# A change to a kernel

A Trainium2 kernel in Tile. Each change is traced through the code before it is run; then its result is given, and at the end why.

## The inputs

From the reference program:

~~~python
kernel_name = 'mk_adj_resnorm_d2_adj_512_70ba11'
def setup_inputs(seed: int = 0):
    np.random.seed(seed)
    _w = jnp.asarray
    def _rec_inputs():
        import jax
        import jax.numpy as jnp
        _gk = jax.random.key(seed)
        x = -0.0005207 + 1.001 * jax.random.normal(jax.random.fold_in(_gk, 1), (64, 256, 512), jnp.float32)
        _a = jax.random.bernoulli(jax.random.fold_in(_gk, 2), 0.0625, (64, 256, 256))
        _a = jnp.logical_or(_a, jnp.eye(256, dtype=bool))
        _af = _a.astype(jnp.float32)
        adj = _af
        _nm = jnp.ones((64, 256), dtype=bool)
        nodemask = _nm
        return x, adj, nodemask
    x, adj, nodemask = _rec_inputs()
    def _L0_gnn_setup():
        import jax, jax.numpy as jnp
        import numpy as np
        N = 4096
        F_IN = 512
        UNITS = 64
        HEADS = 8
        NEG_BIG = -10000000000.0
        key = jax.random.key(seed)
        ks = jax.random.split(key, 7)
        X = jax.random.normal(ks[0], (1, N, F_IN), dtype=jnp.float32)
        A = (jax.random.uniform(ks[1], (1, N, N)) < 0.008).astype(jnp.float32)
        A = jnp.maximum(A, jnp.eye(N, dtype=jnp.float32)[None])
        glorot = lambda k, shp: jax.random.uniform(k, shp, jnp.float32, -1.0, 1.0) * jnp.sqrt(6.0 / (shp[-2] + shp[-1]))
        W = glorot(ks[2], (HEADS, F_IN, UNITS))
        b = jnp.zeros((HEADS, UNITS), dtype=jnp.float32)
        a_self = glorot(ks[3], (HEADS, UNITS, 1))[..., 0]
        a_neigh = glorot(ks[4], (HEADS, UNITS, 1))[..., 0]
        return {'X': X, 'A': A, 'W': W, 'b': b, 'a_self': a_self, 'a_neigh': a_neigh}
    _L0_gnn_all = _L0_gnn_setup()
    _L0_gnn_in = {k: v for k, v in _L0_gnn_all.items() if k in ('W', 'b', 'a_self', 'a_neigh', )}
    del _L0_gnn_all
    def _L1_gnn_setup():
        import jax, jax.numpy as jnp
        import numpy as np
        HEADS = 8
        DIM_HEAD = 64
        LA = 0.33
        LD = 0.33
        LG = 0.33
        key = jax.random.key(seed)
        ks = jax.random.split(key, 6)
        B, N, D = (4, 1024, 512)
        inner = HEADS * DIM_HEAD
        x = jax.random.normal(ks[0], (B, N, D), jnp.float32)
        mask = jax.random.uniform(ks[1], (B, N)) < 0.9
        adjacency_mat = (jax.random.uniform(ks[2], (B, N, N)) < 0.05).astype(jnp.float32)
        distance_mat = jax.random.uniform(ks[3], (B, N, N), jnp.float32) * 5.0
        W_qkv = jax.random.normal(ks[4], (D, inner * 3), jnp.float32) * 0.02
        W_out = jax.random.normal(ks[5], (inner, D), jnp.float32) * 0.02
        b_out = jnp.zeros((D,), jnp.float32)
        return {'x': x, 'mask': mask, 'adjacency_mat': adjacency_mat, 'distance_mat': distance_mat, 'W_qkv': W_qkv, 'W_out': W_out, 'b_out': b_out}
    _L1_gnn_all = _L1_gnn_setup()
    _L1_gnn_in = {k: v for k, v in _L1_gnn_all.items() if k in ('W_qkv', 'W_out', 'b_out', )}
    del _L1_gnn_all
    return {
        "x": x,
        "adj": adj,
        "nodemask": nodemask,
        "L0_gnn_W": _L0_gnn_in["W"],
        "L0_gnn_b": _L0_gnn_in["b"],
        "L0_gnn_a_self": _L0_gnn_in["a_self"],
        "L0_gnn_a_neigh": _L0_gnn_in["a_neigh"],
        "L1_gnn_W_qkv": _L1_gnn_in["W_qkv"],
        "L1_gnn_W_out": _L1_gnn_in["W_out"],
        "L1_gnn_b_out": _L1_gnn_in["b_out"],
    }
~~~

## The kernel

This version passes the check below. Parts that the changes do not touch are left out, as marked.

~~~python
from contextlib import ExitStack
import concourse.bass as bass
import concourse.tile as tile
from concourse import mybir
from concourse.masks import make_identity
from concourse._compat import with_exitstack
FT = mybir.dt.float32
BF = mybir.dt.bfloat16
U8 = mybir.dt.uint8
AF = mybir.ActivationFunctionType
ALU = mybir.AluOpType
AX = mybir.AxisListType
@with_exitstack
def kernel_body(
    ctx: ExitStack,
    tc: tile.TileContext,
    x: bass.AP,
    adj: bass.AP,
    nodemask: bass.AP,
    w0: bass.AP,
    b0: bass.AP,
    a_self: bass.AP,
# ... lines 23 to 27 left out
):
    nc = tc.nc
    P = 128
    NB, N, F = x.shape
    H, _, U = w0.shape
    T = N // P
    C = F // P
    HG = H // 2
    UA = U + 1
    UX = U + 2
    NEG = 1e10
    HIDE = 2.0**100
    TINY = 1e-30
    LA = 0.33
    L_BOTH = 0.33
    EPS = 1e-5
    consts = ctx.enter_context(tc.tile_pool(name="consts", bufs=1))
    io = ctx.enter_context(tc.tile_pool(name="io", bufs=3))
    work = ctx.enter_context(tc.tile_pool(name="work", bufs=2))
    small = ctx.enter_context(tc.tile_pool(name="small", bufs=4))
    dram = ctx.enter_context(
        tc.tile_pool(name="dram", bufs=3, space=bass.MemoryType.DRAM)
    )
    psum = ctx.enter_context(
        tc.tile_pool(name="psum", bufs=2, space=bass.MemoryType.PSUM)
    )
    def ps_tile(shape, name):
        return psum.tile(shape, FT, tag="mm", name=name, bufs=4)
    matmul = nc.tensor.matmul
    def transpose(dst, src):
        nc.tensor.transpose(dst, src, ident[: src.shape[0], : src.shape[0]])
    traced, last = set(), {}
    def in_order():
        new = []
        for ins in reversed(nc.cur_bb.bb.instructions):
            if ins.name in traced:
                break
            traced.add(ins.name)
            new.append(ins)
        for ins in reversed(new):
            if ins.engine in last:
                tc.add_manual_dep(
                    ins,
                    last[ins.engine],
                    mybir.DependencyInfo(
                        mybir.DependencyClass.NoSync, mybir.DependencyReason.DATA
                    ),
                    reason="order of the source",
                )
            last[ins.engine] = ins.name
    X, XB, ADJB, MROW = {}, {}, {}, {}
    B = 32
    Q = P // B
    def load_blocks(dst, src):
        for q in range(Q):
            nc.sync.dma_start(
                dst[q * B : (q + 1) * B],
                src.rearrange("(k r) (c q s) -> q r c k s", r=B, q=Q, s=B)[q],
            )
    def transpose_blocks(dst, src):
        nc.vector.transpose(
            dst.rearrange("p c n -> p (c n)"), src.rearrange("p c k s -> p (c k s)")
        )
    def load(b):
        XB[b] = io.tile([P, C, N // B, B], FT, tag="xb", name=f"xb_{b}", bufs=1)
        load_blocks(XB[b], x[b])
    def load_adj(b):
        ADJB[b] = io.tile([P, T, N // B, B], FT, tag="adj", name=f"adj_{b}", bufs=1)
        load_blocks(ADJB[b], adj[b])
        MROW[b] = io.tile([P, N], U8, tag="mask", name=f"mask_{b}", bufs=4)
        nc.sync.dma_start(MROW[b], nodemask[b].partition_broadcast(P))
    def load_rows(b):
        X[b] = io.tile([P, T, F], FT, tag="x", name=f"x_{b}", bufs=1)
        nc.sync.dma_start(X[b], x[b].rearrange("(t p) f -> p t f", p=P))
    mask_sb = io.tile([NB, N], U8, tag="mask", name="mask_sb", bufs=4)
    nc.sync.dma_start(mask_sb, nodemask)
    C2, F2 = C // 2, F // 2
    wf_sb = consts.tile([P, 7, C2, HG, UX], FT, name="wf_sb")
    wf12 = work.tile([P, C2, HG, UX], FT, tag="p", name="wf12", bufs=4)
    wf = [[wf_sb[:, 0], wf12], [wf_sb[:, 1], wf_sb[:, 2]]]
    a_bc = io.tile([P, 2, H, U], FT, tag="x1", name="a_bc", bufs=3)
    for k, a in enumerate((a_self, a_neigh)):
        nc.sync.dma_start(
            a_bc[:, k].rearrange("p h u -> p (h u)"),
            a.rearrange("h u -> (h u)").partition_broadcast(P),
        )
    for c in range(C):
        for g in range(2):
            nc.sync.dma_start(
                wf[c // C2][g][:, c % C2, :, :U],
                w0[g * HG : (g + 1) * HG, c * P : (c + 1) * P, :].rearrange("h p u -> p h u"),
            )
        if c == 1:
            load_rows(0)
    b0_bc = consts.tile([P, H, UX], FT, name="b0_bc")
# ... lines 123 to 127 left out
    wqk_sb = consts.tile([P, 7, C2, F], FT, name="wqk_sb")
    wv_sb = consts.tile([P, 7, C2, F2], FT, name="wv_sb")
    bo_bc = consts.tile([P, F], FT, name="bo_bc")
    wo_sb = consts.tile([P, C, F], FT, name="wo_sb")
    ident = consts.tile([P, P], FT, name="ident")
    make_identity(nc, ident)
    eps = consts.tile([P, 1], FT, name="eps")
    nc.vector.memset(eps, EPS)
    neg = consts.tile([P, 1], FT, name="neg")
    nc.vector.memset(neg, -NEG)
    ones = consts.tile([P, P // 4], FT, name="ones")
    nc.vector.memset(ones, 1.0 / LA)
    mhalf = consts.tile([P, T], FT, name="mhalf")
    nc.vector.memset(mhalf, -0.5)
    maskf = work.tile([NB, N], FT, tag="adjT", name="maskf", bufs=1)
# ... lines 143 to 146 left out
    hide = consts.tile([P, T, NB], FT, name="hide")
    nc.vector.tensor_scalar(hide, pm, -1.0, HIDE, op0=ALU.add, op1=ALU.mult)
    m33 = consts.tile([P, T, NB], FT, name="m33")
    nc.vector.tensor_scalar_mul(m33, pm, L_BOTH)
    maskz = work.tile([NB, N], FT, tag="far", name="maskz", bufs=1)
    nc.vector.transpose(maskz, maskf)
    rowmask = consts.tile([P, NB // B, N // B, B], FT, name="rowmask")
# ... lines 154 to 159 left out
    for c in range(C):
        for g in range(2):
            w = wf[c // C2][g][:, c % C2]
            prod = work.tile([P, 2, HG, U], FT, tag="pT", name=f"wa_{c}_{g}", bufs=4)
            nc.vector.tensor_mul(
                prod,
                w[:, :, :U].unsqueeze(1).to_broadcast([P, 2, HG, U]),
                a_bc[:, :, g * HG : (g + 1) * HG, :],
            )
            nc.vector.tensor_reduce(
                w[:, :, U:].rearrange("p h s -> p s h"), prod, AX.X, ALU.add
            )
    def right_factors(w, w12):
        w11, w21, w22, m1, m2, m3, m4 = (w[:, i] for i in range(7))
        nc.vector.tensor_add(m3, w22, w12)
        nc.vector.tensor_sub(m2, m3, w11)
        nc.vector.tensor_sub(m1, w11, w12)
        nc.vector.tensor_sub(m4, w21, m2)
    def load_weights1():
        wk1 = work.tile([P, C2, F], FT, tag="p", name="wk1", bufs=4)
        wv12 = work.tile([P, C2, F2], FT, tag="both", name="wv12", bufs=4)
        parts = w_qkv.rearrange("(k c p) (h s u) -> s k c p h u", k=2, p=P, s=3, u=U)
        def get(dst, s, k, heads=slice(0, H)):
            for c in range(C2):
                nc.sync.dma_start(
                    dst[:, c].rearrange("p (h u) -> p h u", u=U), parts[s, k, c][:, heads]
                )
        get(wqk_sb[:, 0], 0, 0)
        get(wqk_sb[:, 1], 0, 1)
        get(wk1, 1, 0)
        get(wqk_sb[:, 6], 1, 1)
        get(wv_sb[:, 0], 2, 0, slice(0, HG))
        get(wv12, 2, 0, slice(HG, H))
        get(wv_sb[:, 1], 2, 1, slice(0, HG))
        get(wv_sb[:, 2], 2, 1, slice(HG, H))
        nc.sync.dma_start(bo_bc, b_out.partition_broadcast(P))
        nc.sync.dma_start(wo_sb, w_out.rearrange("(c p) f -> p c f", p=P))
        def combine():
            q1, q2, s1, s2, s3, s4, k2 = (wqk_sb[:, i] for i in range(7))
            nc.vector.tensor_add(s1, wk1, k2)
            nc.vector.tensor_sub(s2, s1, q1)
            nc.vector.tensor_sub(s3, q1, wk1)
            nc.vector.tensor_sub(s4, q2, s2)
            right_factors(wv_sb, wv12)
        return combine
    k1, k2 = slice(0, C2), slice(C2, C)
    n1, n2 = slice(0, P), slice(P, N)
    def left_factors(sums, hT):
        t1, t2, t3, t4 = (sums[:, i] for i in range(4))
        nc.vector.tensor_sub(t1, hT[:, k1, n2], hT[:, k1, n1])
        nc.vector.tensor_sub(t2, hT[:, k2, n2], t1)
        nc.vector.tensor_sub(t3, hT[:, k2, n2], hT[:, k1, n2])
        nc.vector.tensor_sub(t4, hT[:, k2, n1], t2)
    BANK = dict(p1="chain", p6="chain", p7="chain", p4="chain", p2="alone", p5="pair", p3="pair")
    FIRST = ("p1", "p2", "p5")
    COPIES = dict(p1=11, p6=12, p7=22, p4=21)
    ADDED = {11: "alone", 22: "pair", 12: "pair"}
    def seven(name, shape, matmuls, out):
        banks = {}
        def product(p):
            if p in FIRST:
                banks[BANK[p]] = ps_tile(shape, f"{name}_{p}")
# ... lines 222 to 232 left out
            if p in COPIES:
                nc.scalar.copy(out[COPIES[p]], dst)
        def add(i):
            nc.vector.tensor_add(out[i], banks[ADDED[i]], out[i])
        return product, add
    def seven_rows(name, hT, sums, w, shape, out):
        left = dict(
            p1=hT[:, k1, n1],
            p2=hT[:, k2, n1],
            p6=sums[:, 1],
            p5=sums[:, 2],
            p7=sums[:, 0],
            p3=sums[:, 3],
            p4=hT[:, k2, n2],
        )
        right = dict(p1=0, p2=1, p6=4, p5=3, p7=5, p3=2, p4=6)
        return seven(
            name,
            shape,
            lambda p, d: [(d, left[p][:, c], w[:, right[p], c]) for c in range(C2)],
            out,
        )
    class LayerNorm:
        def __init__(self, src, b, what):
            self.src = src
            self.sums, self.nmean, self.rstd, self.shift = (
                small.tile([P, T], FT, tag=name, name=f"{name}_{what}_{b}")
                for name in ("sums", "nmean", "rstd", "shift")
            )
        def mean(self):
            nc.gpsimd.tensor_scalar_mul(self.nmean, self.sums, -1.0 / F)
        def squares(self):
            for t in range(T):
                junk = small.tile([P, F], BF, tag="junk", name="junk", bufs=1)
                nc.scalar.activation(
                    junk,
                    self.src[:, t, :],
                    AF.Square,
                    bias=self.nmean[:, t : t + 1],
                    accum_out=self.rstd[:, t : t + 1],
                )
            nc.gpsimd.tensor_scalar(
                self.rstd, self.rstd, 1.0 / F, EPS, op0=ALU.mult, op1=ALU.add
            )
            nc.gpsimd.tensor_tensor(self.rstd, self.rstd, mhalf, op=ALU.pow)
            nc.gpsimd.tensor_mul(self.shift, self.nmean, self.rstd)
        def apply(self):
            for t in range(T):
                nc.scalar.activation(
                    self.src[:, t, :],
                    self.src[:, t, :],
                    AF.Identity,
                    bias=self.shift[:, t : t + 1],
                    scale=self.rstd[:, t : t + 1],
                )
    V0, GB, CCOL, AT, CT = {}, {}, {}, {}, {}
    def proj0(b):
        xT = work.tile([P, C, N], FT, tag="xT", name=f"xT_{b}")
        xC = work.tile([P, 4, C2, P], FT, tag="xC", name=f"xC_{b}", bufs=1)
        V0[b] = work.tile([P, T, H, UX], FT, tag="v0", name=f"v0_{b}", bufs=1)
        GB[b] = work.tile([P, H, N + 1], FT, tag="gb", name=f"gb_{b}", bufs=1)
        CCOL[b] = small.tile([P, T, H], FT, tag="ccol", name=f"ccol_{b}", bufs=2)
        pa = work.tile([P, T, N], FT, tag="adjT", name=f"adjT_{b}", bufs=1)
        FAR = {}
        def far():
            AT[b] = work.tile([P, T, N], FT, tag="at", name=f"at_{b}", bufs=1)
            FAR[0] = work.tile([P, T, N], FT, tag="far", name=f"far_{b}", bufs=1)
            nc.scalar.activation(FAR[0], pa, AF.Exp, scale=-1.0)
            nc.scalar.activation(AT[b], pa, AF.Exp, bias=neg, scale=NEG)
            mrow = small.tile([P, N], FT, tag="mf", name=f"mf_{b}", bufs=1)
            nc.scalar.copy(mrow, MROW[b])
            FAR[1] = mrow
        def shared():
            mrow = FAR[1]
            CT[b] = work.tile([P, T, N], FT, tag="ct", name=f"ct_{b}", bufs=3)
# ... lines 308 to 317 left out
            even = work.tile([P, N], FT, tag="far", name=f"even_{b}", bufs=1)
# ... lines 319 to 323 left out
            )
        def from_rows():
            for t in range(T):
                pt = ps_tile([P, C, P], f"pt_{b}_{t}")
                for c in range(C):
                    transpose(pt[:, c, :], X[b][:, t, c * P : (c + 1) * P])
                nc.scalar.copy(xT[:, :, t * P : (t + 1) * P], pt)
        def rows():
# ... lines 332 to 335 left out
            grow = small.tile([H, N + 1], FT, tag="grow", name=f"grow_{b}", bufs=1)
            nb = small.tile([H, 1], FT, tag="nb", name=f"nb_{b}", bufs=2)
# ... lines 338 to 345 left out
            gs = dram.tile([H, N + 1], FT, tag="gs", name=f"gs_{b}")
            nc.sync.dma_start(gs, grow)
            nc.sync.dma_start(
                GB[b].rearrange("p h n -> p (h n)"),
                gs.rearrange("h n -> (h n)").partition_broadcast(P),
            )
        def columns():
            nd = small.tile([P, T, H], FT, tag="nd", name=f"nd_{b}", bufs=2)
            nc.vector.tensor_sub(
                nd,
                V0[b][:, :, :, U + 1],
                GB[b][:, :, N].unsqueeze(1).to_broadcast([P, T, H]),
            )
            nc.scalar.activation(CCOL[b], nd, AF.Exp, scale=0.8)
            nc.scalar.activation(V0[b][:, :, :, U], nd, AF.Exp, scale=0.2)
        def halves(t, g):
            return V0[b][:, t, g * HG : (g + 1) * HG]
        product, add = seven_rows(
            f"pf_{b}",
            xT,
            xC,
            wf_sb,
            [P, HG, UX],
            {10 * (t + 1) + g + 1: halves(t, g) for t in range(T) for g in range(2)},
        )
        def bias():
            nc.vector.tensor_add(
                V0[b], V0[b], b0_bc.unsqueeze(1).to_broadcast([P, T, H, UX])
            )
        def features(t):
            for g in range(2):
                pf = ps_tile([P, HG, UX], f"pf_{b}_{t}_{g}")
                for c in range(C):
                    matmul(
                        pf,
                        xT[:, c, t * P : (t + 1) * P],
                        wf[c // C2][g][:, c % C2],
                        start=(c == 0),
                        stop=(c == C - 1),
                    )
                nc.vector.tensor_add(halves(t, g), pf, b0_bc[:, g * HG : (g + 1) * HG])
        def scaled(h):
            for t in range(T):
                nc.scalar.activation(
                    V0[b][:, t, h, :U],
                    V0[b][:, t, h, :U],
                    AF.Copy,
                    scale=V0[b][:, t, h, U : U + 1],
                )
        def transposes():
            transpose_blocks(xT, XB[b])
            left_factors(xC, xT)
        return dict(
            xT=transposes,
            product=product,
            add=add,
            bias=bias,
# ... lines 403 to 411 left out
    X1, NORM = {}, {}
    def attend0(b):
        pT = {}
        def weights(h):
            pT[h] = work.tile([P, T, N], FT, tag="pT", name=f"pT_{b}_{h}", bufs=4)
            for j in range(T):
                nc.vector.scalar_tensor_tensor(
                    pT[h][:, j, :],
                    GB[b][:, h, :N],
                    CCOL[b][:, j, h : h + 1],
                    AT[b][:, j, :],
                    op0=ALU.max,
                    op1=ALU.mult,
                )
        AV = {}
        def product(g, t):
            if t == 0:
                AV[g] = psum.tile([P, T, F], FT, tag="sc", name=f"av0_{b}_{g}", bufs=2)
# ... lines 430 to 440 left out
        def norm0(g, t):
            if b not in X1:
                X1[b] = io.tile([P, T, F], FT, tag="x1", name=f"x1_{b}", bufs=3)
            av = AV[g][:, t, : HG * UA].rearrange("p (h u) -> p h u", u=UA)
            rec = small.tile([P, HG], FT, tag="rec", name=f"rec0_{b}_{g}_{t}")
            nc.vector.reciprocal(rec, av[:, :, U])
            s = slice(g * HG * U, (g + 1) * HG * U)
            nc.vector.tensor_mul(
                X1[b][:, t, s].rearrange("p (h u) -> p h u", u=U),
                av[:, :, :U],
                rec.unsqueeze(2).to_broadcast([P, HG, U]),
            )
        def end():
            ln = NORM["l0", b] = LayerNorm(X1[b], b, "l0")
            for t in range(T):
                nc.vector.scalar_tensor_tensor(
                    X1[b][:, t, :],
                    X1[b][:, t, :],
                    0.0,
                    X[b][:, t, :],
                    op0=ALU.max,
                    op1=ALU.add,
                    accum_out=ln.sums[:, t : t + 1],
                )
            ln.mean()
            X.pop(b)
        return dict(
# ... lines 468 to 471 left out
            squares=lambda: NORM["l0", b].squares(),
            norm=lambda: NORM.pop(("l0", b)).apply(),
        )
    QK, V1 = {}, {}
    def proj1(b):
        hT = work.tile([P, C, N], FT, tag="xT", name=f"hT_{b}")
        hC = work.tile([P, 4, C2, P], FT, tag="hC", name=f"hC_{b}", bufs=1)
        QK[b] = work.tile([P, HG, 2, N], FT, tag="qk", name=f"qk_{b}", bufs=1)
        V1[b] = work.tile([P, T, H, U], FT, tag="v1", name=f"v1_{b}")
        hb = io.tile([P, C, N // B, B], FT, tag="hb", name=f"hb_{b}", bufs=1)
        hs = dram.tile([N, F], FT, tag="hs", name=f"hs_{b}")
        right = dict(
            p1=hT[:, k1, n1],
            p2=hT[:, k2, n1],
            p6=hC[:, 1],
            p5=hC[:, 0],
            p7=hC[:, 2],
            p3=hT[:, k2, n2],
            p4=hC[:, 3],
        )
        left = dict(p1=0, p2=1, p6=3, p5=2, p7=4, p3=5, p4=6)
        qk, qk_add = seven(
            f"pq_{b}",
            [P, HG, P],
            lambda p, d: [
                (d[:, g, :], wqk_sb[:, left[p], c, g * P : (g + 1) * P], right[p][:, c])
                for g in range(HG)
                for c in range(C2)
            ],
            {
                10 * (s + 1) + t + 1: QK[b][:, :, s, t * P : (t + 1) * P]
                for s in range(2)
                for t in range(T)
            },
        )
        v, v_add = seven_rows(
            f"pv_{b}",
            hT,
            hC,
            wv_sb,
            [P, F2],
            {
                10 * (t + 1) + g + 1: V1[b][:, t, g * HG : (g + 1) * HG].rearrange(
                    "p h u -> p (h u)"
                )
                for t in range(T)
                for g in range(2)
            },
        )
        def rows_to_blocks():
            nc.sync.dma_start(hs.rearrange("(t p) f -> p t f", p=P), X1[b])
            load_blocks(hb, hs)
        def transposes():
            transpose_blocks(hT, hb)
            left_factors(hC, hT)
        return dict(
            blocks=rows_to_blocks,
            hT=transposes,
            qk=qk,
            qk_add=qk_add,
            values=v,
            v_add=v_add,
        )
    PROBS, REC = {}, {}
    def softmax1(b):
        PROBS[b] = [
            work.tile([P, 2, T, N], FT, tag="p", name=f"p_{b}_{g}", bufs=4)
            for g in range(HG)
        ]
        both = {}
        def scores(g):
            pz = psum.tile([P, 2, T, N], FT, tag="sc", name=f"pz_{b}_{g}", bufs=2)
# ... lines 544 to 562 left out
        def pairs(g):
            p = PROBS[b][g]
            both[g] = work.tile([P, 2, N], FT, tag="both", name=f"both_{b}_{g}", bufs=4)
            nc.vector.scalar_tensor_tensor(
                both[g], p[:, :, 0, :], TINY, p[:, :, 1, :], op0=ALU.add, op1=ALU.add
            )
        def sums(pd, g):
            for r in range(2):
                k = 2 * (g % 2) + r
                matmul(
                    pd[k * 32 : (k + 1) * 32, g // 2, :],
                    ones,
                    both[g][:, r, :],
                    start=True,
                    stop=True,
                    tile_position=(0, 32 * k),
                )
        PD = {}
        def row_sums():
            pd = ps_tile([P, 2, N], f"pd_{b}")
            for g in range(HG):
                sums(pd, g)
            PD[0] = pd
        def invert():
            K = 2 * N // B
            zd = work.tile([P, K, B], FT, tag="far", name=f"zd_{b}", bufs=1)
# ... lines 589 to 591 left out
            inv = small.tile([P, K], FT, tag="inv", name=f"inv_{b}", bufs=2)
# ... lines 593 to 599 left out
            rec = work.tile([P, 2, N], FT, tag="rec1", name=f"rec1_{b}", bufs=1)
# ... lines 601 to 603 left out
            REC[b] = work.tile([P, 4, 2, N], FT, tag="rb", name=f"rb_{b}", bufs=1)
            rs = dram.tile([4, 2, N], FT, tag="rs", name=f"rs_{b}")
# ... lines 606 to 611 left out
    def attend1(b):
        oT = work.tile([P, C, N], FT, tag="oT", name=f"oT_{b}", bufs=1)
        av = {}
        def weights(g):
            p, k = PROBS[b][g], 2 * (g % 2)
            nc.vector.tensor_mul(
                p,
                p,
                REC[b][:, k : k + 2, g // 2, :]
                .unsqueeze(2)
                .to_broadcast([P, 2, T, N]),
            )
            nc.vector.tensor_add(
                p, p, CT[b].unsqueeze(1).to_broadcast([P, 2, T, N])
            )
# ... lines 627 to 654 left out
        PO = {}
        def values_project(g):
# ... lines 657 to 667 left out
            if g == 0:
                PO[0] = psum.tile([P, T, F], FT, tag="sc", name=f"po_{b}", bufs=2)
            for t in range(T):
# ... lines 671 to 677 left out
                if g == C - 1:
                    sum_up(PO[0][:, t, :], t)
        def residual():
            nc.vector.tensor_add(
                X1[b], X1[b], bo_bc.unsqueeze(1).to_broadcast([P, T, F])
            )
        def project(t):
            po = ps_tile([P, F], f"po_{b}_{t}")
            for c in range(C):
                matmul(
                    po,
                    oT[:, c, t * P : (t + 1) * P],
                    wo_sb[:, c, :],
                    start=(c == 0),
                    stop=(c == C - 1),
                )
            sum_up(po, t)
        def store():
            NORM.pop(("l1", b)).apply()
            nc.sync.dma_start(out[b].rearrange("(t p) f -> p t f", p=P), X1[b])
# ... lines 698 to 707 left out
        proj0=proj0, attend0=attend0, proj1=proj1, softmax1=softmax1, attend1=attend1
    )
    S = {}
    def do(stage, b, step, *args):
        if 0 <= b < NB:
            if (stage, b) not in S:
                S[stage, b] = stages[stage](b)
            S[stage, b][step](*args)
            in_order()
    def start():
        do("proj0", 0, "xT_rows")
        for t in range(T):
            do("proj0", 0, "features", t)
        do("proj0", 0, "rows")
        do("proj0", 0, "aT")
        do("proj0", 0, "far")
        do("proj0", 0, "shared")
        do("proj0", 0, "columns")
        for h in range(H):
            do("proj0", 0, "scaled", h)
    def attention0_beside_projections1(b):
        do("attend1", b - 3, "squares")
        do("proj1", b - 1, "qk", "p1")
        do("proj1", b - 1, "qk", "p2")
        if b > 0:
            do("proj0", b, "columns")
        do("proj1", b - 1, "qk", "p6")
        for h in range(HG):
            if b > 0:
                do("proj0", b, "scaled", h)
            do("attend0", b, "weights", h)
        do("attend1", b - 3, "store")
        do("proj1", b - 1, "qk_add", 11)
        do("proj1", b - 1, "qk", "p5")
        do("proj1", b - 1, "qk", "p7")
        do("attend1", b - 2, "residual")
        do("proj1", b - 1, "qk_add", 22)
        do("attend0", b, "product", 0, 0)
        if b > 0:
            for h in range(HG, H):
                do("proj0", b, "scaled", h)
        do("proj1", b - 1, "qk", "p4")
# ... lines 750 to 755 left out
        do("proj1", b - 1, "qk", "p3")
        do("proj1", b - 1, "qk_add", 12)
        do("proj0", b + 1, "xT")
        if b + 2 < NB:
# ... lines 760 to 797 left out
    def attention1_beside_projections0(b):
        do("attend1", b - 2, "values", 0)
        do("attend1", b - 2, "values", 1)
        do("softmax1", b - 1, "scores", 0)
        do("proj0", b + 1, "shared")
        do("softmax1", b - 1, "both", 0)
        do("softmax1", b - 1, "scores", 1)
        do("softmax1", b - 1, "both", 1)
        do("proj0", b + 1, "bias")
        do("attend1", b - 2, "values", 2)
        do("attend1", b - 2, "values", 3)
        do("softmax1", b - 1, "scores", 2)
        do("softmax1", b - 1, "both", 2)
        do("softmax1", b - 1, "scores", 3)
        do("softmax1", b - 1, "both", 3)
        do("attend1", b - 2, "project", 0)
        do("proj0", b + 1, "rows")
        do("proj1", b, "hT")
        do("attend1", b - 2, "project", 1)
        do("softmax1", b - 1, "sums")
        do("softmax1", b - 1, "invert")
        ps_tile([P, F], f"turn_{b}")
    def end():
        b = NB - 1
        do("proj1", b, "qk", "p1")
        do("attend1", b - 2, "squares")
        do("attend1", b - 2, "store")
        do("proj1", b, "qk", "p2")
        do("proj1", b, "qk_add", 11)
        do("proj1", b, "qk", "p6")
        do("attend1", b - 1, "weights", 0)
        do("proj1", b, "qk", "p5")
        do("proj1", b, "qk", "p7")
        do("proj1", b, "qk_add", 22)
        do("attend1", b - 1, "weights", 1)
        do("proj1", b, "qk", "p4")
        do("proj1", b, "qk", "p3")
        do("proj1", b, "qk_add", 12)
        do("attend1", b - 1, "weights", 2)
        do("attend1", b - 1, "weights", 3)
        do("attend1", b - 1, "values", 0)
        do("attend1", b - 1, "values", 1)
        do("attend1", b - 1, "residual")
        do("attend1", b, "residual")
        do("softmax1", b, "scores", 0)
        do("softmax1", b, "both", 0)
        do("softmax1", b, "scores", 1)
        do("softmax1", b, "both", 1)
        do("attend1", b - 1, "values", 2)
        do("attend1", b - 1, "values", 3)
        do("softmax1", b, "scores", 2)
        do("softmax1", b, "both", 2)
        do("softmax1", b, "scores", 3)
        do("softmax1", b, "both", 3)
        for name in ("p1", "p2", "p6", "p5", "p7"):
            do("proj1", b, "values", name)
        do("proj1", b, "v_add", 11)
        do("proj1", b, "v_add", 22)
        do("proj1", b, "values", "p4")
        do("proj1", b, "values", "p3")
        do("proj1", b, "v_add", 12)
        do("softmax1", b, "sums")
        do("softmax1", b, "invert")
        do("attend1", b - 1, "project", 0)
        do("attend1", b - 1, "project", 1)
        do("attend1", b - 1, "squares")
        do("attend1", b - 1, "store")
        for g in range(HG):
            do("attend1", b, "weights", g)
            do("attend1", b, "values_project", g)
        do("attend1", b, "squares")
        do("attend1", b, "store")
    in_order()
    start()
    if NB > 1:
        load(1)
        load_adj(1)
    right_factors(wf_sb, wf12)
    combine_weights1 = load_weights1()
    in_order()
    for b in range(NB):
        attention0_beside_projections1(b)
        if b == 0:
            combine_weights1()
            in_order()
        attention1_beside_projections0(b)
    end()
_INS = [
# ... lines 886 to 896 left out
def kernel(**inputs):
# ... lines 898 to 904 left out
    for name in _INS:
# ... lines 906 to 909 left out
        args.append(
            nc.dram_tensor(
# ... lines 912 to 917 left out
    args.append(
        nc.dram_tensor(
# ... lines 920 to 927 left out
~~~

## The check

Each version is built for the chip and then run in the instruction-level simulator with its race detector on. The run must end, and the outputs must be finite and agree with the reference within bounds. A version can fail by a data race, a semaphore race, a deadlock, NaN or inf, wrong values, a read of memory that it has not written, or a refusal by the build. The simulator fills memory that was never written with NaN and refuses most reads of bytes that still belong to an earlier tile. Tile gives a tile its slot at its first write; tiles of one tag take their slots in the order in which the code first writes them, while other ready work may be reordered; a deadlock over slots is found when the kernel is built.

## Change 1, to the kernel above

~~~diff
--- before.py
+++ after.py
@@ -105,20 +105,23 @@
     wf_sb = consts.tile([P, 7, C2, HG, UX], FT, name="wf_sb")
     wf12 = work.tile([P, C2, HG, UX], FT, tag="p", name="wf12", bufs=4)
     wf = [[wf_sb[:, 0], wf12], [wf_sb[:, 1], wf_sb[:, 2]]]
-    a_bc = io.tile([P, 2, H, U], FT, tag="x1", name="a_bc", bufs=3)
-    for k, a in enumerate((a_self, a_neigh)):
-        nc.sync.dma_start(
-            a_bc[:, k].rearrange("p h u -> p (h u)"),
-            a.rearrange("h u -> (h u)").partition_broadcast(P),
-        )
-    for c in range(C):
-        for g in range(2):
-            nc.sync.dma_start(
+    for g in range(2):
+        for c in range(C):
+            nc.scalar.dma_start(
                 wf[c // C2][g][:, c % C2, :, :U],
                 w0[g * HG : (g + 1) * HG, c * P : (c + 1) * P, :].rearrange("h p u -> p h u"),
             )
-        if c == 1:
-            load_rows(0)
+    X[0] = io.tile([P, T, F], FT, tag="x", name="x_0", bufs=1)
+    for t in range(T):
+        nc.sync.dma_start(X[0][:, t, :], x[0, t * P : (t + 1) * P, :])
+    a2 = consts.tile([P, HG, 2, 2], FT, name="a2")
+    nc.vector.memset(a2, 0.0)
+    for k, a in enumerate((a_self, a_neigh)):
+        for r in range(2):
+            nc.sync.dma_start(
+                a2[r * U : (r + 1) * U, :, r, k],
+                a.rearrange("(g r) u -> r u g", r=2)[r],
+            )
     b0_bc = consts.tile([P, H, UX], FT, name="b0_bc")
     nc.vector.memset(b0_bc, 0.0)
     nc.sync.dma_start(
@@ -157,18 +160,6 @@
                 rowmask[k * B : (k + 1) * B, g].rearrange("p i b -> p (i b)"),
                 maskz[g * B : (g + 1) * B, :],
             )
-    for c in range(C):
-        for g in range(2):
-            w = wf[c // C2][g][:, c % C2]
-            prod = work.tile([P, 2, HG, U], FT, tag="pT", name=f"wa_{c}_{g}", bufs=4)
-            nc.vector.tensor_mul(
-                prod,
-                w[:, :, :U].unsqueeze(1).to_broadcast([P, 2, HG, U]),
-                a_bc[:, :, g * HG : (g + 1) * HG, :],
-            )
-            nc.vector.tensor_reduce(
-                w[:, :, U:].rearrange("p h s -> p s h"), prod, AX.X, ALU.add
-            )
     def right_factors(w, w12):
         w11, w21, w22, m1, m2, m3, m4 = (w[:, i] for i in range(7))
         nc.vector.tensor_add(m3, w22, w12)
@@ -192,15 +183,18 @@
         get(wv12, 2, 0, slice(HG, H))
         get(wv_sb[:, 1], 2, 1, slice(0, HG))
         get(wv_sb[:, 2], 2, 1, slice(HG, H))
-        nc.sync.dma_start(bo_bc, b_out.partition_broadcast(P))
-        nc.sync.dma_start(wo_sb, w_out.rearrange("(c p) f -> p c f", p=P))
-        def combine():
+        def combine(part):
             q1, q2, s1, s2, s3, s4, k2 = (wqk_sb[:, i] for i in range(7))
-            nc.vector.tensor_add(s1, wk1, k2)
-            nc.vector.tensor_sub(s2, s1, q1)
-            nc.vector.tensor_sub(s3, q1, wk1)
-            nc.vector.tensor_sub(s4, q2, s2)
-            right_factors(wv_sb, wv12)
+            if part == 0:
+                nc.vector.tensor_add(s1, wk1, k2)
+                nc.vector.tensor_sub(s2, s1, q1)
+            elif part == 1:
+                nc.vector.tensor_sub(s3, q1, wk1)
+            elif part == 2:
+                nc.vector.tensor_sub(s4, q2, s2)
+            else:
+                right_factors(wv_sb, wv12)
+            in_order()
         return combine
     k1, k2 = slice(0, C2), slice(C2, C)
     n1, n2 = slice(0, P), slice(P, N)
@@ -259,10 +253,10 @@
                 small.tile([P, T], FT, tag=name, name=f"{name}_{what}_{b}")
                 for name in ("sums", "nmean", "rstd", "shift")
             )
-        def mean(self):
-            nc.gpsimd.tensor_scalar_mul(self.nmean, self.sums, -1.0 / F)
-        def squares(self):
-            for t in range(T):
+        def mean(self, ts=slice(0, T)):
+            nc.gpsimd.tensor_scalar_mul(self.nmean[:, ts], self.sums[:, ts], -1.0 / F)
+        def squares(self, ts=slice(0, T)):
+            for t in range(ts.start, ts.stop):
                 junk = small.tile([P, F], BF, tag="junk", name="junk", bufs=1)
                 nc.scalar.activation(
                     junk,
@@ -271,13 +265,14 @@
                     bias=self.nmean[:, t : t + 1],
                     accum_out=self.rstd[:, t : t + 1],
                 )
+            rstd = self.rstd[:, ts]
             nc.gpsimd.tensor_scalar(
-                self.rstd, self.rstd, 1.0 / F, EPS, op0=ALU.mult, op1=ALU.add
-            )
-            nc.gpsimd.tensor_tensor(self.rstd, self.rstd, mhalf, op=ALU.pow)
-            nc.gpsimd.tensor_mul(self.shift, self.nmean, self.rstd)
-        def apply(self):
-            for t in range(T):
+                rstd, rstd, 1.0 / F, EPS, op0=ALU.mult, op1=ALU.add
+            )
+            nc.gpsimd.tensor_tensor(rstd, rstd, mhalf[:, ts], op=ALU.pow)
+            nc.gpsimd.tensor_mul(self.shift[:, ts], self.nmean[:, ts], rstd)
+        def apply(self, ts=slice(0, T)):
+            for t in range(ts.start, ts.stop):
                 nc.scalar.activation(
                     self.src[:, t, :],
                     self.src[:, t, :],
@@ -286,11 +281,40 @@
                     scale=self.rstd[:, t : t + 1],
                 )
     V0, GB, CCOL, AT, CT = {}, {}, {}, {}, {}
+    SEL = {}
+    def attention_vectors():
+        pwa = ps_tile([P, HG, C, 4], "pwa")
+        for g in range(HG):
+            pw = psum.tile([P, C, P], FT, tag="sc", name=f"pw_{g}", bufs=2)
+            for c in range(C):
+                for r in range(2):
+                    transpose(
+                        pw[r * U : (r + 1) * U, c, :],
+                        wf[c // C2][g // 2][:, c % C2, 2 * (g % 2) + r, :U],
+                    )
+            wT = work.tile([P, C, P], FT, tag="pT", name=f"wT_{g}", bufs=4)
+            nc.scalar.copy(wT, pw)
+            for c in range(C):
+                matmul(pwa[:, g, c, :], wT[:, c, :], a2[:, g], start=True, stop=True)
+            for k in range(2):
+                nc.vector.tensor_copy(
+                    wf[k][g // 2][:, :, 2 * (g % 2) : 2 * (g % 2) + 2, U:],
+                    pwa[:, g, k * C2 : (k + 1) * C2, :].rearrange("p c (r s) -> p c r s", r=2),
+                )
+    def selectors():
+        sel = SEL[0] = work.tile([H, H + 1, P], FT, tag="rb", name="sel", bufs=1)
+        nc.vector.memset(sel[:, H, :], 1.0)
+        nc.vector.tensor_copy(
+            sel[:, :H, :], ident[:H, :H].unsqueeze(2).to_broadcast([H, H, P])
+        )
     def proj0(b):
         xT = work.tile([P, C, N], FT, tag="xT", name=f"xT_{b}")
-        xC = work.tile([P, 4, C2, P], FT, tag="xC", name=f"xC_{b}", bufs=1)
+        if b > 1:
+            xC = work.tile([P, 4, C2, P], FT, tag="xC", name=f"xC_{b}", bufs=1)
         V0[b] = work.tile([P, T, H, UX], FT, tag="v0", name=f"v0_{b}", bufs=1)
-        GB[b] = work.tile([P, H, N + 1], FT, tag="gb", name=f"gb_{b}", bufs=1)
+        if b > 1:
+            gb = work.tile([P, H, N + 1], FT, tag="gb", name=f"gb_{b}", bufs=1)
+            GB[b] = [gb[:, h, :N] for h in range(H)]
         CCOL[b] = small.tile([P, T, H], FT, tag="ccol", name=f"ccol_{b}", bufs=2)
         pa = work.tile([P, T, N], FT, tag="adjT", name=f"adjT_{b}", bufs=1)
         FAR = {}
@@ -346,44 +370,85 @@
             gs = dram.tile([H, N + 1], FT, tag="gs", name=f"gs_{b}")
             nc.sync.dma_start(gs, grow)
             nc.sync.dma_start(
-                GB[b].rearrange("p h n -> p (h n)"),
+                gb.rearrange("p h n -> p (h n)"),
                 gs.rearrange("h n -> (h n)").partition_broadcast(P),
             )
+        ROW = {}
+        def maxima():
+            pr = psum.tile([P, T, F], FT, tag="sc", name=f"pr_{b}", bufs=2)
+            ps = pr[:H, 0, :].rearrange("h (s n) -> h s n", s=2)
+            for s in range(2):
+                for t in range(T):
+                    transpose(ps[:, s, t * P : (t + 1) * P], V0[b][:, t, :, U + s])
+            grow = small.tile([H, N + 1], FT, tag="grow", name=f"grow_{b}", bufs=1)
+            nb = small.tile([H, 1], FT, tag="nb", name=f"nb_{b}", bufs=2)
+            nc.vector.tensor_reduce(grow[:, N : N + 1], ps[:, 1, :], AX.X, ALU.max)
+            nc.vector.tensor_scalar_mul(nb, grow[:, N : N + 1], -0.8)
+            nc.scalar.activation(grow[:, :N], ps[:, 0, :], AF.Exp, bias=nb, scale=-0.8)
+            diag = small.tile([H, H], FT, tag="diag", name=f"diag_{b}", bufs=1)
+            nc.vector.tensor_scalar_mul(diag, ident[:H, :H], grow[:, N : N + 1])
+            matmul(pr[:, 1, :H], SEL[0][:, H, :], diag, start=True, stop=True)
+            ROW["max"] = pr[:, 1, :H]
+            ROW["rows"] = grow
+        def factors():
+            grow = ROW["rows"]
+            nc.vector.tensor_scalar(
+                grow[:, :N], grow[:, :N], 1.0, TINY, op0=ALU.min, op1=ALU.max
+            )
+            GB[b] = []
+            for g in range(2):
+                pg = psum.tile([P, HG, N], FT, tag="sc", name=f"pg_{b}_{g}", bufs=2)
+                for k in range(HG):
+                    matmul(
+                        pg[:, k, :],
+                        SEL[0][:, g * HG + k, :],
+                        grow[:, :N],
+                        start=True,
+                        stop=True,
+                    )
+                    GB[b].append(pg[:, k, :])
         def columns():
             nd = small.tile([P, T, H], FT, tag="nd", name=f"nd_{b}", bufs=2)
             nc.vector.tensor_sub(
                 nd,
                 V0[b][:, :, :, U + 1],
-                GB[b][:, :, N].unsqueeze(1).to_broadcast([P, T, H]),
+                (gb[:, :, N] if b > 1 else ROW["max"])
+                .unsqueeze(1)
+                .to_broadcast([P, T, H]),
             )
             nc.scalar.activation(CCOL[b], nd, AF.Exp, scale=0.8)
             nc.scalar.activation(V0[b][:, :, :, U], nd, AF.Exp, scale=0.2)
         def halves(t, g):
             return V0[b][:, t, g * HG : (g + 1) * HG]
-        product, add = seven_rows(
-            f"pf_{b}",
-            xT,
-            xC,
-            wf_sb,
-            [P, HG, UX],
-            {10 * (t + 1) + g + 1: halves(t, g) for t in range(T) for g in range(2)},
-        )
+        product, add = None, None
+        if b > 1:
+            product, add = seven_rows(
+                f"pf_{b}",
+                xT,
+                xC,
+                wf_sb,
+                [P, HG, UX],
+                {10 * (t + 1) + g + 1: halves(t, g) for t in range(T) for g in range(2)},
+            )
         def bias():
             nc.vector.tensor_add(
                 V0[b], V0[b], b0_bc.unsqueeze(1).to_broadcast([P, T, H, UX])
             )
-        def features(t):
-            for g in range(2):
-                pf = ps_tile([P, HG, UX], f"pf_{b}_{t}_{g}")
-                for c in range(C):
-                    matmul(
-                        pf,
-                        xT[:, c, t * P : (t + 1) * P],
-                        wf[c // C2][g][:, c % C2],
-                        start=(c == 0),
-                        stop=(c == C - 1),
-                    )
-                nc.vector.tensor_add(halves(t, g), pf, b0_bc[:, g * HG : (g + 1) * HG])
+        PF = {}
+        def features(t, g):
+            pf = PF[t, g] = ps_tile([P, HG, UX], f"pf_{b}_{t}_{g}")
+            for c in range(C):
+                matmul(
+                    pf,
+                    xT[:, c, t * P : (t + 1) * P],
+                    wf[c // C2][g][:, c % C2],
+                    start=(c == 0),
+                    stop=(c == C - 1),
+                )
+        def copied(t, g):
+            nc.vector.tensor_add(
+                halves(t, g), PF.pop((t, g)), b0_bc[:, g * HG : (g + 1) * HG]
+            )
         def scaled(h):
             for t in range(T):
                 nc.scalar.activation(
@@ -394,8 +459,12 @@
                 )
         def transposes():
             transpose_blocks(xT, XB[b])
-            left_factors(xC, xT)
+            if b > 1:
+                left_factors(xC, xT)
         return dict(
+            copied=copied,
+            maxima=maxima,
+            factors=factors,
             xT=transposes,
             product=product,
             add=add,
@@ -413,11 +482,12 @@
     def attend0(b):
         pT = {}
         def weights(h):
-            pT[h] = work.tile([P, T, N], FT, tag="pT", name=f"pT_{b}_{h}", bufs=4)
+            tag = "pT" if b > 0 or h < HG else "p" if h < HG + 2 else "both"
+            pT[h] = work.tile([P, T, N], FT, tag=tag, name=f"pT_{b}_{h}", bufs=4)
             for j in range(T):
                 nc.vector.scalar_tensor_tensor(
                     pT[h][:, j, :],
-                    GB[b][:, h, :N],
+                    GB[b][h],
                     CCOL[b][:, j, h : h + 1],
                     AT[b][:, j, :],
                     op0=ALU.max,
@@ -450,9 +520,11 @@
                 av[:, :, :U],
                 rec.unsqueeze(2).to_broadcast([P, HG, U]),
             )
-        def end():
-            ln = NORM["l0", b] = LayerNorm(X1[b], b, "l0")
-            for t in range(T):
+        def end(ts=slice(0, T)):
+            if ts.start == 0:
+                NORM["l0", b] = LayerNorm(X1[b], b, "l0")
+            ln = NORM["l0", b]
+            for t in range(ts.start, ts.stop):
                 nc.vector.scalar_tensor_tensor(
                     X1[b][:, t, :],
                     X1[b][:, t, :],
@@ -462,15 +534,16 @@
                     op1=ALU.add,
                     accum_out=ln.sums[:, t : t + 1],
                 )
-            ln.mean()
-            X.pop(b)
+            ln.mean(ts)
+            if ts.stop == T:
+                X.pop(b)
         return dict(
             weights=weights,
             product=product,
             norm0=norm0,
             end=end,
-            squares=lambda: NORM["l0", b].squares(),
-            norm=lambda: NORM.pop(("l0", b)).apply(),
+            squares=lambda *ts: NORM["l0", b].squares(*ts),
+            norm=lambda *ts: NORM["l0", b].apply(*ts),
         )
     QK, V1 = {}, {}
     def proj1(b):
@@ -478,8 +551,9 @@
         hC = work.tile([P, 4, C2, P], FT, tag="hC", name=f"hC_{b}", bufs=1)
         QK[b] = work.tile([P, HG, 2, N], FT, tag="qk", name=f"qk_{b}", bufs=1)
         V1[b] = work.tile([P, T, H, U], FT, tag="v1", name=f"v1_{b}")
-        hb = io.tile([P, C, N // B, B], FT, tag="hb", name=f"hb_{b}", bufs=1)
-        hs = dram.tile([N, F], FT, tag="hs", name=f"hs_{b}")
+        if b > 0:
+            hb = io.tile([P, C, N // B, B], FT, tag="hb", name=f"hb_{b}", bufs=1)
+            hs = dram.tile([N, F], FT, tag="hs", name=f"hs_{b}")
         right = dict(
             p1=hT[:, k1, n1],
             p2=hT[:, k2, n1],
@@ -524,7 +598,16 @@
         def transposes():
             transpose_blocks(hT, hb)
             left_factors(hC, hT)
+        PT = {}
+        def from_rows(t):
+            if t == 0:
+                PT[0] = psum.tile([P, T, C, P], FT, tag="sc", name=f"ph_{b}", bufs=2)
+            for c in range(C):
+                transpose(PT[0][:, t, c, :], X1[b][:, t, c * P : (c + 1) * P])
+            nc.scalar.copy(hT[:, :, t * P : (t + 1) * P], PT[0][:, t])
         return dict(
+            from_rows=from_rows,
+            hC=lambda: left_factors(hC, hT),
             blocks=rows_to_blocks,
             hT=transposes,
             qk=qk,
@@ -715,47 +798,120 @@
             S[stage, b][step](*args)
             in_order()
     def start():
+        tiles = [slice(t, t + 1) for t in range(T)]
+        selectors()
+        in_order()
         do("proj0", 0, "xT_rows")
+        attention_vectors()
+        in_order()
+        for g in range(2):
+            for t in range(T):
+                do("proj0", 0, "features", t, g)
+                do("proj0", 0, "copied", t, g)
+            if g == 0:
+                do("proj0", 0, "aT")
+                load_adj(1)
+        do("proj0", 0, "far")
+        do("proj0", 0, "maxima")
+        do("proj0", 0, "columns")
+        do("proj0", 0, "factors")
+        do("proj0", 1, "xT")
+        for h in range(HG):
+            do("proj0", 0, "scaled", h)
+            do("attend0", 0, "weights", h)
+        do("proj0", 1, "features", 0, 0)
+        do("proj0", 1, "features", 0, 1)
+        do("attend0", 0, "product", 0, 0)
+        do("attend0", 0, "product", 0, 1)
+        for h in range(HG, H):
+            do("proj0", 0, "scaled", h)
+            do("attend0", 0, "weights", h)
+        do("proj0", 1, "features", 1, 0)
+        do("attend0", 0, "product", 1, 0)
+        do("attend0", 0, "product", 1, 1)
+        do("proj0", 1, "features", 1, 1)
+        do("attend0", 0, "norm0", 0, 0)
+        do("attend0", 0, "norm0", 1, 0)
+        do("attend0", 0, "end", tiles[0])
+        do("attend0", 0, "squares", tiles[0])
+        do("attend0", 0, "norm0", 0, 1)
+        do("attend0", 0, "norm0", 1, 1)
+        do("attend0", 0, "end", tiles[1])
+        do("attend0", 0, "squares", tiles[1])
+        do("attend0", 0, "norm", tiles[0])
+        do("proj1", 0, "from_rows", 0)
+        do("attend0", 0, "norm", tiles[1])
+        combine_weights1(0)
+        do("proj1", 0, "qk", "p1")
+        do("proj1", 0, "from_rows", 1)
+        do("proj1", 0, "hC")
+        do("proj1", 0, "qk", "p2")
+        do("proj1", 0, "qk", "p6")
+        do("proj1", 0, "qk_add", 11)
+        load_rows(1)
+        if NB > 2:
+            load(2)
         for t in range(T):
-            do("proj0", 0, "features", t)
-        do("proj0", 0, "rows")
-        do("proj0", 0, "aT")
-        do("proj0", 0, "far")
+            for g in range(2):
+                do("proj0", 1, "copied", t, g)
+        combine_weights1(1)
         do("proj0", 0, "shared")
-        do("proj0", 0, "columns")
-        for h in range(H):
-            do("proj0", 0, "scaled", h)
+        do("proj0", 1, "aT")
+        if NB > 2:
+            load_adj(2)
+        do("proj0", 1, "far")
+        do("proj1", 0, "qk", "p5")
+        do("proj1", 0, "qk", "p7")
+        do("proj0", 1, "maxima")
+        do("proj0", 1, "columns")
+        do("proj0", 1, "factors")
+        combine_weights1(2)
+        do("proj1", 0, "qk_add", 22)
     def attention0_beside_projections1(b):
-        do("attend1", b - 3, "squares")
-        do("proj1", b - 1, "qk", "p1")
-        do("proj1", b - 1, "qk", "p2")
-        if b > 0:
+        if b > 1:
+            do("attend1", b - 3, "squares")
+            do("proj1", b - 1, "qk", "p1")
+            do("proj1", b - 1, "qk", "p2")
             do("proj0", b, "columns")
-        do("proj1", b - 1, "qk", "p6")
+            do("proj1", b - 1, "qk", "p6")
         for h in range(HG):
-            if b > 0:
-                do("proj0", b, "scaled", h)
+            do("proj0", b, "scaled", h)
             do("attend0", b, "weights", h)
-        do("attend1", b - 3, "store")
-        do("proj1", b - 1, "qk_add", 11)
-        do("proj1", b - 1, "qk", "p5")
-        do("proj1", b - 1, "qk", "p7")
-        do("attend1", b - 2, "residual")
-        do("proj1", b - 1, "qk_add", 22)
+        if b > 1:
+            do("attend1", b - 3, "store")
+            do("proj1", b - 1, "qk_add", 11)
+            do("proj1", b - 1, "qk", "p5")
+            do("proj1", b - 1, "qk", "p7")
+            do("attend1", b - 2, "residual")
+            do("proj1", b - 1, "qk_add", 22)
+        else:
+            do("proj1", b - 1, "qk", "p4")
+            do("proj1", b - 1, "qk", "p3")
+            do("proj1", b - 1, "qk_add", 12)
         do("attend0", b, "product", 0, 0)
-        if b > 0:
-            for h in range(HG, H):
-                do("proj0", b, "scaled", h)
-        do("proj1", b - 1, "qk", "p4")
+        for h in range(HG, H):
+            do("proj0", b, "scaled", h)
+        if b > 1:
+            do("proj1", b - 1, "qk", "p4")
         do("attend0", b, "product", 0, 1)
         do("attend1", b - 2, "weights", 0)
         for h in range(HG, H):
             do("attend0", b, "weights", h)
         do("attend0", b, "norm0", 0, 0)
         do("attend0", b, "norm0", 0, 1)
-        do("proj1", b - 1, "qk", "p3")
-        do("proj1", b - 1, "qk_add", 12)
+        if b > 1:
+            do("proj1", b - 1, "qk", "p3")
+            do("proj1", b - 1, "qk_add", 12)
+        else:
+            do("proj0", 1, "shared")
+            combine_weights1(3)
+            right_factors(wf_sb, wf12)
+            in_order()
         do("proj0", b + 1, "xT")
+        if b == 1:
+            nc.sync.dma_start(bo_bc, b_out.partition_broadcast(P))
+            nc.sync.dma_start(wo_sb, w_out.rearrange("(c p) f -> p c f", p=P))
+            in_order()
         if b + 2 < NB:
             load(b + 2)
         do("proj1", b - 1, "values", "p1")
@@ -868,18 +1024,11 @@
         do("attend1", b, "squares")
         do("attend1", b, "store")
     in_order()
+    load(1)
+    combine_weights1 = load_weights1()
     start()
-    if NB > 1:
-        load(1)
-        load_adj(1)
-    right_factors(wf_sb, wf12)
-    combine_weights1 = load_weights1()
-    in_order()
-    for b in range(NB):
+    for b in range(1, NB):
         attention0_beside_projections1(b)
-        if b == 0:
-            combine_weights1()
-            in_order()
         attention1_beside_projections0(b)
     end()
 _INS = [
~~~

### Trace

1. The diff in order.
   - Weight loads move to `nc.scalar.dma_start`; `X[0]` loads as two row tiles; `a_bc` (tag "x1") becomes `a2` in consts.
   - The `prod` loop (tag "pT") goes; `attention_vectors` replaces it, with `pwa` (PSUM "mm"), `pw` (PSUM "sc") and `wT` ("pT").
   - `combine` is cut into parts 0 to 3, and the `bo_bc`/`wo_sb` loads move to b == 1.
   - `LayerNorm` and `end` take tile ranges.
   - `selectors` puts `sel` in tag "rb".
   - `proj0` drops `xC`, `gb` and the seven products for b of 0 and 1; `maxima` and `factors` put `pr` and `pg` in "sc".
   - `features(t, g)` now only fills a "mm" tile; `copied(t, g)` drains it later.
   - `attend0` reads `GB[b][h]`; batch 0 puts some `pT` in "p" and "both".
   - `proj1` gains `from_rows` (PSUM "sc") and `hC`.
   - `start` interleaves batches 0 and 1; the main loop starts at 1.

2. Attention vectors. `pw[r * U : (r + 1) * U, c, :]` takes a transpose of a [128, 64] source, so each output is [64, 128] on partitions 0 to 63 or 64 to 127. `a2[r * U : (r + 1) * U, :, r, k]` uses the same halves, and `memset(a2, 0.0)` covers the other r. The product has one column per (r, s), which the tensor_copy reads as `p c (r s)`. All bytes of `w[..., U:]` are written for g // 2 of 0 and 1 and k of 0 and 1, before `features`. Values agree with the old reduction.

3. SBUF tags. "p" has 4 slots: `wf12`, `wk1`, `pT_0_4`, `pT_0_5`. The next users are `p_0_0` onward in softmax1 of batch 0, after `right_factors` and `combine_weights1(1)` in source order. "both" holds `wv12`, `pT_0_6`, `pT_0_7`: three of four. "pT" takes four `wT` and then `pT_0_0` to `pT_0_3`. "rb" holds `sel` until `factors` of batch 1, and `REC[b]` tiles come later. These close on the counts.

4. PSUM "sc", two slots of two banks ([P, T, F] is 4096 bytes a partition). After `pw_0` to `pw_3` come `pr_0`, `pg_0_0`, `pg_0_1`. `pg_0_1` needs `pr_0` released, whose last reader is `columns`, called before `factors`. `AV[0]` follows `pg_0_0` after weights 0 to 3; `AV[1]` follows `pg_0_1` after weights 4 to 7. `ph_0` follows `AV[0]` after `norm0(0, 1)`. `pr_1` follows `AV[1]`, `pg_1_0` follows `ph_0`, `pg_1_1` follows `pr_1`. Each release precedes its demand, so this tag closes.

5. PSUM "mm", `bufs=4`, for batch 0. `pt_0_0`, `pt_0_1` and `pwa` are drained by their copies. Each `features(t, g)` of batch 0 is followed at once by `copied(t, g)`, whose tensor_add frees the tile. Never more than four tiles are live here.

6. PSUM "mm" for batch 1. `start` calls `features` with (0, 0), (0, 1), (1, 0) and (1, 1), each doing `pf = PF[t, g] = ps_tile(...)`. The only reader is `copied`, through `PF.pop((t, g))`. From the fourth call on, all four slots hold `pf_1_*`. Nothing printed between them and the next demand reads a PF tile: the calls are attend0's `norm0`, `end`, `squares` and `norm`, then `from_rows(0)` and `combine_weights1(0)`, and `from_rows` uses "sc".
   The next "mm" request is `do("proj1", 0, "qk", "p1")`: p1 is in `FIRST`, so `banks[BANK[p]] = ps_tile(...)` asks for a fifth tile. Some matmul inside the partly left-out `product` must first write it, and Tile cannot give it a slot until a `pf_1_*` is released.

7. Can `copied` of batch 1 run ahead and free a slot? In source order, after `qk p1` come `from_rows(1)`, `hC`, `qk p2`, `qk p6`, `qk_add 11`, then the `copied` loop. `do` ends each step with `in_order()`, which gives every instruction a dependency on the previous one of its engine through `tc.add_manual_dep`. So neither the scheduler's freedom nor priority can lift the tensor_add.
   The chain on real engines:
   - p1's matmul (TensorE) waits for the release of `pf_1_0_0`, that is for `copied(0, 0)` on VectorE.
   - `copied(0, 0)` follows `qk_add 11` and, before it, `left_factors(hC, hT)` on VectorE.
   - `left_factors` reads `hT[:, k1, n2]`, written by `nc.scalar.copy` in `from_rows(1)`.
   - That copy reads the transposes of `from_rows(1)`, on TensorE after p1's matmul in the forced order.
   The cycle is closed. `qk_add 11` closes a second one, since it reads bank "alone" that p2 fills, and p2 needs a sixth tile.

8. Could the tag be larger, or the pf tiles elsewhere? `psum.tile(shape, FT, tag="mm", name=name, bufs=4)` fixes four slots, and "sc" takes the other four of the eight banks (the Trainium skill's PSUM page gives 8 banks of 2 KiB a partition). `pf` is [P, 4, 66], 1056 bytes, padded to a bank each. No sharing is possible, so the suspicion stands.

9. Remaining places. `rows` uses `gb`, unbound for b of 0 and 1, but it is called only for b + 1 of 2 and up. `right_factors(wf_sb, wf12)` comes at b == 1 after all batch-1 features have read `wf12`, and before the batch-2 products need m1 to m4. `X[1]` follows `X[0]` after `end(tiles[1])`. VectorE reads `GB[b][h]` from PSUM with the other tensor, `AT`, in SBUF, so only one tensor input is in PSUM, as the PSUM page of the Trainium skill requires. The loading of adjacency batch 0 lies in left-out lines. The small rank difference of `pwa[:, g, c, :]` against `a2[:, g]` is 4 columns either way; whether the builder minds is not shown.

10. Weighing. Values, SBUF tags and "sc" slots close. The certain fault is in "mm": four undrained `pf_1_*` tiles when `qk p1` needs a fifth, with the draining tensor_adds tied behind work that needs that matmul. It holds on every schedule, and a slot deadlock is found at build. A refusal over an operand shape is a lesser possibility. The forecast is a deadlock.

Verdict before the run: it deadlocks (chance of passing: 3 in 100).

### Result

The version deadlocked.

~~~text
DeadlockException: Deadlock detected!
Tile pq_0_p1_461 (needed by I-462, InstMatmult from kernel.py::219) is waiting for a slot of tag 'mm' of pool 'psum' (bufs=4); all of that tag's slots are held by pf_1_0_0_342, pf_1_0_1_347, pf_1_1_0_389, pf_1_1_1_411.
Tile adj_2_519 (needed by I-520, InstDMACopy from kernel.py::83) is waiting for a slot of tag 'adj' of pool 'io' (bufs=1); all of that tag's slots are held by adj_1_264.
If the tiles on a line above must be live at the same time, raise bufs= for their tag or give some of them another tag.
  line 1072, in kernel: with _tile.TileContext(nc) as tc:
~~~

## Trying a fix

Steps 6 and 7 found this: pq_0_p1_461 is the fifth demand on tag 'mm' (bufs=4) while pf_1_0_0_342, pf_1_0_1_347, pf_1_1_0_389 and pf_1_1_1_411 await `copied`. The adj_2_519 line is a consequence: adj_1_264 likely waits for batch 1's `aT`, behind the stuck VectorE work. The copies must precede `qk` p1.

~~~diff
--- before.py
+++ after.py
@@ -843,4 +843,7 @@
         do("attend0", 0, "norm", tiles[1])
         combine_weights1(0)
+        for t in range(T):
+            for g in range(2):
+                do("proj0", 1, "copied", t, g)
         do("proj1", 0, "qk", "p1")
         do("proj1", 0, "from_rows", 1)
@@ -852,7 +855,4 @@
         if NB > 2:
             load(2)
-        for t in range(T):
-            for g in range(2):
-                do("proj0", 1, "copied", t, g)
         combine_weights1(1)
         do("proj0", 0, "shared")
~~~

The four tensor_adds depend only on finished features and on the release of `V0[0]`, whose last printed readers, the batch 0 products, come earlier. All four "mm" slots are then free, and chain, alone and pair need three. The "sc" order is unchanged, and `aT` of batch 1 can release adj_1. The remaining risk is a fault in left-out steps or in values, which the deadlock hid; a pass is likelier than not. Chance of passing: 84 in 100.

The patched version was refused by the build.

~~~text
DOES NOT COMPILE: (Matmult: I-185)Source Kernel "kernel:"File "kernel.py",line 58 [INTERNAL_ERROR] [NCC_IBIR151] PSUM partition on transpose matrix multiplication outputs must be 0, got partition 64 instead!
[cut]
~~~

### A second try, on top of the first

The first fault is gone: no slot deadlock is reported, and a refusal by the build that it hid now shows. The message, cut after its first frames, says that instruction I-185, a Matmult from line 58, is a transpose whose PSUM output starts at partition 64 instead of 0. Among the printed calls of the helper `transpose`, only that of `attention_vectors` leaves partition 0: with U = 64 and r = 1, `pw[r * U : (r + 1) * U, c, :]` starts at 64. Change 1 added it. The calls in `maxima` and both `from_rows` start at 0. The repair must keep both heads stacked, since `wT` and `a2` rely on it. A plain matmul against `ident` gives the same transposed values without transpose mode, as `sums` already writes at nonzero partitions.

~~~diff
--- before.py
+++ after.py
@@ -289,7 +289,11 @@
             for c in range(C):
                 for r in range(2):
-                    transpose(
+                    matmul(
                         pw[r * U : (r + 1) * U, c, :],
                         wf[c // C2][g // 2][:, c % C2, 2 * (g % 2) + r, :U],
+                        ident,
+                        start=True,
+                        stop=True,
+                        tile_position=(0, r * U),
                     )
             wT = work.tile([P, C, P], FT, tag="pT", name=f"wT_{g}", bufs=4)
~~~

The stationary operand is [128, 64] and `ident` is [128, 128], so each product is the [64, 128] transpose, at column tile 0 or 64. Each matmul starts and stops its own sum, and the two halves lie in different quadrants, so no partial sum is lost. No tile or slot is added. The risks are how the builder takes a 64-column tile position, and a further refusal or wrong value hidden behind this one; the odds still favour a pass. Chance of passing: 80 in 100.

The patched version passed the check.

The run confirms both repairs together; neither hunk was run alone in a passing version, and the patched version was not run on a chip. The patch cures both faults. It gives up the late place of all four `copied` calls: by the slot counts, draining only two tiles before p1 would serve p1 and p2. The first forecast's "last printed readers" guessed at `product` in `attend0`, whose body is partly left out; the printed lines show no read of `V0[0]` there. What that try says of `adj_1_264` and `aT` rests on left-out lines too.

## Why change 1 failed

The rule comes from the code, `bufs=4` with the manual dependencies: a tag's slot is reusable only once its holder's readers have run, so when all of that tag's slots are held, the holders' readers must not all be ordered behind work that needs the next tile. The message confirms which tile waits and which four hold the slots. The old kernel was protected because `features`, called there only for batch 0, ran `nc.vector.tensor_add` straight after each group, and batch 1 went through the `seven_rows` products.

The second rule comes from the build's own message: for a float32 transpose in transpose mode, as here, the output must start at PSUM partition 0. It says nothing against a plain matmul there, and the same product of the data with `ident` passed. The old kernel was protected because it built the attention columns with `tensor_mul` and `tensor_reduce`, and its printed transposes all start at partition 0. This refusal stayed hidden until the slot deadlock was gone.

On a chip. The build stops while the instructions are being ordered, so no program exists and nothing reaches a chip.

The trace in hindsight. Steps 6 and 7 decided the first result, and they hold. The second fault lay in the lines of step 2, which named the outputs on partitions 64 to 127 and checked their values, but did not ask whether a transpose may start there. Step 10 allowed for a refusal, though over an operand shape.

Recounted: [P, 4, 66] in fp32 is 1056 bytes, one padded bank; "sc" takes two slots of 4096 bytes, four banks, so 4 + 4 = 8.

The trace did not foresee the `adj_2_519` line. Step 9's doubt over the shape of `a2[:, g]` is settled for the check: that line is unchanged in the patched version, which passes. Step 9's other left-out point, adjacency of batch 0, decided nothing.

To carry over. When a fill is split from its drain and issue order is pinned per engine, count the undrained tiles of the tag at each next request, and check that the drain's predecessors do not include the requester. Check also the start partition of each new transpose output, apart from its values.
